# A change to a kernel

A Trainium2 kernel in raw Bass. Each change is traced through the code before it is run; then its result is given, and at the end why.

## The inputs

From the reference program:

~~~python
kernel_name = 'mk_gnn_resnorm_d4_gnn_r64_9af2a5'
~~~

The reference program's inputs, by name, type and shape:

~~~text
x: float32 [10000, 512]
src: int32 [2500]
dst: int32 [2500]
edge_attr_20: float32 [2500, 20]
edge_attr_4: float32 [2500, 4]
edge_attr_64: float32 [2500, 64]
edge_weight: float32 [2500]
L0_gnn_W1: float32 [1088, 512]
L0_gnn_b1: float32 [512]
L0_gnn_W2: float32 [512, 512]
L0_gnn_b2: float32 [512]
L0_gnn_W3: float32 [1024, 512]
L0_gnn_b3: float32 [512]
L0_gnn_W4: float32 [512, 512]
L0_gnn_b4: float32 [512]
L0_gnn_gamma: float32 [512]
L0_gnn_beta: float32 [512]
L1_gnn_W_l: float32 [512, 512]
L1_gnn_b_l: float32 [512]
L1_gnn_W_r: float32 [512, 512]
L1_gnn_gamma: float32 [512]
L1_gnn_beta: float32 [512]
L2_gnn_w_in2f_s: float32 [128, 32]
L2_gnn_w_in2f_v: float32 [128, 32]
L2_gnn_W1: float32 [20, 32]
L2_gnn_b1: float32 [32]
L2_gnn_W2: float32 [32, 192]
L2_gnn_b2: float32 [192]
L2_gnn_w_f2o1_s: float32 [64, 128]
L2_gnn_w_f2o1_v: float32 [64, 128]
L2_gnn_w_f2o2_s: float32 [128, 128]
L2_gnn_w_f2o2_v: float32 [128, 128]
L3_gnn_W: float32 [512, 1536]
~~~

## The kernel

This version passes the check below. Parts that the changes do not touch are left out, as marked.

~~~python
from contextlib import ExitStack, contextmanager
import numpy as np
import concourse.bass as bass
from concourse import mybir
F32 = mybir.dt.float32
I32 = mybir.dt.int32
ALU = mybir.AluOpType
ACT = mybir.ActivationFunctionType
AX_X = mybir.AxisListType.X
P = 128
N = 10000
D = 512
KB = D // P
E = 2500
EDGE_TILES = -(-E // P)
LAST_START = E - P
OVERLAP = (EDGE_TILES - 1) * P - LAST_START
ROWS = 10240
NODE_TILES = ROWS // P
LAST_VALID_TILE = N // P
GROUP = 4
GROUPS = EDGE_TILES // GROUP
EDGE64, EDGE20 = 64, 20
F = 32
B = 128
HEADS = 8
HD = D // HEADS
ATT = D + HEADS
LN_EPS = 1e-5
# ... lines 30 to 35 stand in the diff
MISH_ONE = 10.0
class Shared:
    pass
def at_rows(index_column):
    return bass.IndirectOffsetOnAxis(ap=index_column, axis=0)
def message_phase(nc, k):
    with phase(nc, "m_") as (sb, ps, sem), ExitStack() as ctx:
        w1 = sb("w1", [P, 2 * KB, D])
        w1a = sb("w1a", [EDGE64, D])
        w2 = sb("w2", [P, KB, D])
        w3b = sb("w3b", [P, KB, D])
        bias = sb("bias", [P, 2, KB])
        attrT = [sb(f"attrT{i}", [EDGE64, D]) for i in range(2)]
        x_in = sb("x_in", [P, 2, 2, D])
        xT = sb("xT", [P, 2, 2, KB, D])
        hidT = [sb("hid1T", [P, 2, KB, D]), sb("hid2T", [P, 2, KB, D])]
        h = sb("h", [P, 2, D])
        low = sb("low", [P, 2, D])
        den = sb("den", [P, 2, D])
        msg = sb("msg", [P, 2, D])
        tile_sum = sb("tile_sum", [P, 2, D])
        p_T = [ps(f"p_T{i}", [P, D]) for i in range(2)]
        p_H = [ps(f"p_H{i}", [P, D]) for i in range(3)]
        p_F = ps("p_F", [P, D])
        p_C = ps("p_C", [P, D])
# ... lines 61 to 74 left out
        y4, cut = sb("y4", [P, EDGE_TILES, 4]), sb("cut", [P, EDGE_TILES])
# ... lines 76 to 99 left out
        STEPS = CHUNKS // GROUPS
# ... lines 101 to 104 left out
        def _(sp):
# ... lines 106 to 134 left out
        def _(pool):
# ... lines 136 to 151 left out
            def scatter(n):
# ... lines 153 to 158 left out
                pool.indirect_dma_start(
                    k.sum0[:, :], at_rows(k.unique[:, 1, n:n + 1]),
                    tile_sum[:, n % 2, :], None, compute_op=ALU.add).then_inc(scattered, 16)
# ... lines 162 to 176 left out
        def _(pe):
# ... lines 178 to 212 left out
            for layer, g, q in slots:
                if g < GROUPS:
# ... lines 215 to 218 left out
                    cols = slice(q * P, (q + 1) * P)
# ... lines 220 to 256 left out
        def _(act):
# ... lines 258 to 278 left out
            def filter_logarithms(g):
                act.wait_ge(pos_done, g + 1)
                for i, (out, in_, func, bias, scale) in enumerate((
# ... lines 282 to 286 left out
                    nc.scalar.activation(out[:, :], in_, func, bias=bias, scale=scale).then_inc(act_h, 1)
# ... lines 288 to 291 left out
            for i, b in enumerate((k.L0_b1, k.L0_b2)):
                for q in range(KB):
                    act.dma_start(bias[:, i, q:q + 1], b[q * P:(q + 1) * P].rearrange("(p a) -> p a", a=1)
# ... lines 295 to 303 left out
            for layer, g, q in slots:
                if g < GROUPS:
# ... lines 306 to 311 left out
                    nc.scalar.activation(den[:, c % 2, :], den[:, c % 2, :], ACT.Square, bias=1.0
                                         ).then_inc(den_done, 1)
                    act.wait_ge(den_done, 3 * c + 1)
                    nc.scalar.activation(den[:, c % 2, :], den[:, c % 2, :], ACT.Ln, bias=1.0).then_inc(den_done, 1)
# ... lines 316 to 329 left out
        def _(dve):
# ... lines 331 to 346 left out
            def compare(s, same):
# ... lines 348 to 352 left out
                for g in range(GROUPS):
                    tiles = slice(g * GROUP, (g + 1) * GROUP)
# ... lines 355 to 361 left out
                step(nc.vector.tensor_tensor(unique_f[:, s, :], unique_f[:, s, :], col_f[:, s, :], ALU.add))
# ... lines 363 to 366 left out
            def count(n):
                t, part = n // PARTS, n % PARTS
                step(nc.vector.tensor_scalar(counted[:, :], row_i[:, part * (E // PARTS):(part + 1) * (E // PARTS)],
                                             col_f[:, 1, t:t + 1], None, ALU.is_equal, ALU.add,
                                             accum_out=degree[:, part, t:t + 1]))
            def filter_positive(g):
# ... lines 373 to 375 left out
                nc.vector.tensor_scalar(hT[0:F, :], p_F[0:F, :], b1e[:, 0:1], 0.0, ALU.add, ALU.max
                                        ).then_inc(pos_done, 1)
            def filter_softplus(g):
                dve.wait_ge(pos_done, g + 1)
                dve.wait_ge(act_h, 3 * g + 3)
                nc.vector.scalar_tensor_tensor(out=hT[0:F, :], in0=mag[:, :], scalar=-LOG2,
                                               in1=hT[0:F, :], op0=ALU.add, op1=ALU.add).then_inc(h20_done, 1)
# ... lines 383 to 411 left out
            for layer, g, q in slots:
                if g < GROUPS:
# ... lines 414 to 417 left out
                    nc.vector.tensor_scalar(h[:, c % 2, :], p_H[c % 3][:, :], -2.0 if layer else 1.0,
                                            bias[:, layer, q:q + 1], ALU.mult, ALU.add).then_inc(h_done, 1)
# ... lines 420 to 428 left out
                    for _ in range(COUNTS[c % STEPS]):
                        count(counts)
# ... lines 431 to 439 left out
            for part in range(1, PARTS):
                step(nc.vector.tensor_tensor(degree[:, 0, :], degree[:, 0, :], degree[:, part, :], ALU.add))
# ... lines 442 to 446 left out
def phase(nc, prefix):
    sems = []
    with ExitStack() as ctx:
        def sem(name):
            sems.append(nc.alloc_semaphore(prefix + name))
            return sems[-1]
        yield (lambda name, shape, dt=F32: ctx.enter_context(nc.sbuf_tensor(prefix + name, shape, dt)),
               lambda name, shape: ctx.enter_context(nc.psum_tensor(prefix + name, shape, F32)), sem)
    nc.clear_and_free_semaphores(sems)
    nc.all_engine_barrier()
def row_scale(pool, k, var, mean, tmp, rstd, shift, done, base, norms=1):
    factor, add = (1.0, LN_EPS) if norms == 1 else (1.0 + LN_EPS + LN_EPS ** 2, LN_EPS ** 3)
    nc = k.nc
    pool.sem_inc(k.passed_pool, 1)
    nc.gpsimd.tensor_scalar(tmp, var, factor, add, ALU.mult, ALU.add).then_inc(done, 1)
# ... lines 462 to 466 left out
def dense_phase(nc, k):
    k.state = nc.dram_tensor("state", [ROWS, STATE], F32).ap()
    k.aw_rows = nc.dram_tensor("aw_rows", [EDGE_TILES, P * HEADS], F32).ap()
    with phase(nc, "d_") as (sb, ps, sem), ExitStack() as ctx:
        two = lambda name, shape=(P, D): [sb(f"{name}{i}", list(shape)) for i in range(2)]
        xT, x, z, h, low, den, u, uT = (two("xT", (P, KB, P)), two("x"), two("z"), two("h"),
                                        two("low"), two("den"), two("u"), two("uT", (P, KB, P)))
        xb, y, yn, yg, xbeta, zz, x1, x1T, p_row, p_sq = (
            two("xb"), two("y"), two("yn"), two("yg"), two("xbeta"), two("zz"), two("x1"),
            two("x1T", (P, KB, P)), two("p"), two("psq"))
        stats, mv, small = two("stats", (P, 2, 6)), two("mv", (P, 2, 2)), two("small", (P, 2, 4))
# ... lines 478 to 486 left out
        o_done, xb_done, y_done, st_done, mv_done, sc_done, yn_done, xbeta_done, yg_done, zz_done = (
            sem(n) for n in ("o", "xb", "y", "st", "mv", "sc", "yn", "xbeta", "yg", "zz"))
        st2_done, mv2_done, sc2_done, x1_done, x1_turned, x1T_done, p_done, row_done, sq_done, acc_done = (
            sem(n) for n in ("st2", "mv2", "sc2", "x1", "x1_turned", "x1T", "pp", "row", "sq", "acc"))
# ... lines 491 to 507 left out
        def rows(table, i):
            return table[bass.ds(i * P, P), :]
        block = ctx.enter_context(nc.Block())
        @block.sync
        def _(sp):
            def load(i, b):
# ... lines 514 to 519 left out
                sp.dma_start(z[b][:, :], rows(k.sum0, i)).then_inc(z_in[b], 16)
            def load_x(i, b):
# ... lines 522 to 524 left out
                sp.dma_start(x[b][:, :], rows(k.x, i)).then_inc(x_in[b], 16)
            sp.wait_ge(filled, 2)
            def store_x1(i, b):
                sp.wait_ge(x1_done, i + 1)
                sp.dma_start(rows(k.x1, i), x1[b][:, :]).then_inc(x1_out[b], 16)
            def store_p(i, b):
                sp.wait_ge(row_done, i + 1)
                sp.dma_start(rows(k.p, i), p_row[b][:, :]).then_inc(p_out[b], 16)
            def fill(i, b):
                sp.dma_start(rows(k.sum2, i), empty[:, 0:8 * F]).then_inc(tables_set, 16)
                sp.dma_start(rows(k.state, i), empty[:, :]).then_inc(tables_set, 16)
# ... lines 536 to 541 left out
        def _(pe):
# ... lines 543 to 547 left out
            def transposes(out, row, done):
                for c in range(KB):
                    last = nc.tensor.transpose(out[:, c * P:(c + 1) * P], row[:, c * P:(c + 1) * P], k.ident[:, :])
# ... lines 551 to 553 left out
            def turn_x1(i, b):
# ... lines 555 to 557 left out
                transposes(p_xT, x1[b], x1_turned)
# ... lines 559 to 585 left out
        def _(act):
            first = lambda i: isinstance(i, int) and i < 2
            nc.scalar.preload_act_table_set(ACT_SET)
            for out, row in ((b4_row, k.L0_b4), (gamma_row, k.L0_gamma), (beta_row, k.L0_beta)):
                act.dma_start(out[:, :], row.rearrange("(a n) -> a n", a=1).to_broadcast([P, D])).then_inc(rows_in, 16)
# ... lines 591 to 598 left out
            def normalise_y(i, b):
# ... lines 600 to 602 left out
                nc.scalar.activation(yn[b][:, :], y[b][:, :], ACT.Identity, bias=small[b][:, 0, 2:3],
# ... lines 604 to 610 left out
            def denominator(i, b):
# ... lines 612 to 616 left out
                nc.scalar.activation(den[b][:, :], den[b][:, :], ACT.Square, bias=1.0).then_inc(den_done, 1)
                act.wait_ge(den_done, 3 * i + 1)
                nc.scalar.activation(den[b][:, :], den[b][:, :], ACT.Ln, bias=1.0).then_inc(den_done, 1)
                act.wait_ge(den_done, 3 * i + 2)
                nc.scalar.activation(den[b][:, :], den[b][:, :], ACT.Exp, scale=-1.0).then_inc(den_done, 1)
            def normalise_x1(i, b):
# ... lines 623 to 626 left out
                nc.scalar.activation(x1[b][:, :], zz[b][:, :], ACT.Identity, bias=small[b][:, 1, 2:3],
# ... lines 628 to 638 left out
        def _(dve):
            first = lambda i: isinstance(i, int) and i < 2
            def residual(i, b):
# ... lines 642 to 645 left out
                nc.vector.tensor_tensor(y[b][:, :], p_o[b][:, :], xb[b][:, :], ALU.add).then_inc(y_done, 1)
                dve.wait_ge(y_done, i + 1)
                nc.vector.bn_stats(stats[b][:, 0, :], y[b][:, :]).then_inc(st_done, 1)
# ... lines 649 to 652 left out
                nc.vector.bn_aggr(mv[b][:, 0, :], stats[b][:, 0, :]).then_inc(mv_done, 1)
            def accumulate(i, b):
# ... lines 655 to 661 left out
                for s, part in enumerate((p_row, p_sq)):
                    if valid:
                        nc.vector.tensor_tensor(k.column_acc[0:valid, s, :], k.column_acc[0:valid, s, :],
                                                part[b][0:valid, :], ALU.add).then_inc(acc_done, 1)
            def hidden(i, b):
# ... lines 667 to 670 left out
                nc.vector.tensor_tensor(h[b][:, :], p_h[b][:, :], z[b][:, :], ALU.add).then_inc(h_done, 1)
# ... lines 672 to 675 left out
            def second_norm(i, b):
# ... lines 677 to 680 left out
                nc.vector.tensor_tensor(zz[b][:, :], yg[b][:, :], xbeta[b][:, :], ALU.add).then_inc(zz_done, 1)
                dve.wait_ge(zz_done, i + 1)
                nc.vector.bn_stats(stats[b][:, 1, :], zz[b][:, :]).then_inc(st2_done, 1)
# ... lines 684 to 687 left out
                nc.vector.bn_aggr(mv[b][:, 1, :], stats[b][:, 1, :]).then_inc(mv2_done, 1)
# ... lines 689 to 698 left out
        def _(pool):
# ... lines 700 to 703 left out
            def add_beta(i, b):
# ... lines 705 to 707 left out
                nc.gpsimd.tensor_tensor(xbeta[b][:, :], x[b][:, :], beta_row[:, :], ALU.add).then_inc(xbeta_done, 1)
# ... lines 709 to 714 left out
            def add_b4(i, b):
# ... lines 716 to 718 left out
                nc.gpsimd.tensor_tensor(xb[b][:, :], x[b][:, :], b4_row[:, :], ALU.add).then_inc(xb_done, 1)
# ... lines 720 to 731 left out
def aggregate_phase(nc, k):
    with phase(nc, "a_") as (sb, ps, sem), ExitStack() as ctx:
# ... lines 734 to 749 left out
        def _(sp):
# ... lines 751 to 754 left out
        def _(pool):
            for t in range(EDGE_TILES):
                if t >= 4:
                    pool.wait_ge(x_in[t % 4], 16 * (t // 4))
                pool.indirect_dma_start(k.src_rows_sb[:, t, :], None, k.x1[:, :], at_rows(k.index[:, 0, t:t + 1])
# ... lines 760 to 763 left out
            for t in range(EDGE_TILES):
# ... lines 765 to 767 left out
                pool.indirect_dma_start(k.p[:, :], at_rows(k.unique[:, 1, t:t + 1]), tile_sum[:, t, :], None,
                                        compute_op=ALU.add).then_inc(scattered, 16)
# ... lines 770 to 778 left out
        def _(pe):
# ... lines 780 to 815 left out
        def _(act):
# ... lines 817 to 842 left out
        def _(dve):
            count = [0]
            def correct(part, rows, factor):
                if count[0] >= 2:
                    dve.wait_ge(corrected, count[0] - 1)
                nc.vector.scalar_tensor_tensor(out=k.column_acc[:, part, :], in0=rows, scalar=factor,
                                               in1=k.column_acc[:, part, :], op0=ALU.mult, op1=ALU.add
                                               ).then_inc(corrected, 1)
                count[0] += 1
# ... lines 852 to 867 left out
            def step(ins):
                n[0] += 1
                ins.then_inc(fin, 1)
                dve.wait_ge(fin, n[0])
            step(nc.vector.tensor_scalar(mean[:, :], p_sum[:, :], 1.0 / N, None, ALU.mult))
            step(nc.vector.tensor_tensor(tmp[:, :], mean[:, :], mean[:, :], ALU.mult))
            step(nc.vector.scalar_tensor_tensor(out=var[:, :], in0=p_sq[:, :], scalar=1.0 / N, in1=tmp[:, :],
                                                op0=ALU.mult, op1=ALU.subtract))
            step(nc.vector.tensor_scalar(var[:, :], var[:, :], 0.0, LN_EPS, ALU.max, ALU.add))
            ident = k.ident[:, :].rearrange("p (a f) -> p a f", a=1).to_broadcast([P, KB, P])
            tmp3 = tmp[:, :].rearrange("p (c f) -> p c f", c=KB)
            step(nc.vector.tensor_tensor(tmp3, var[:, :].rearrange("p (c f) -> p c f", c=KB), ident, ALU.mult))
            step(nc.vector.tensor_reduce(compact[:, :], tmp3, AX_X, ALU.add))
            dve.wait_ge(power_done, 1)
            nc.vector.tensor_tensor(diag[:, :].rearrange("p (c f) -> p c f", c=KB), ident,
                                    power[:, :].rearrange("p (c a) -> p c a", a=1).to_broadcast([P, KB, P]),
                                    ALU.mult).then_inc(diag_done, 1)
            dve.wait_ge(power_spread, 1)
            step(nc.vector.tensor_tensor(k.bn_scale[:, :], p_T[0][:, :], gamma[:, :], ALU.mult))
            step(nc.vector.tensor_tensor(mean[:, :], mean[:, :], bl[:, :], ALU.add))
            step(nc.vector.tensor_tensor(mean[:, :], bl[:, :], mean[:, :], ALU.subtract))
            step(nc.vector.tensor_tensor(mean[:, :], mean[:, :], k.bn_scale[:, :], ALU.mult))
            step(nc.vector.tensor_tensor(k.bn_shift[:, :], mean[:, :], beta[:, :], ALU.add))
def tail_buffers(nc, k):
    k.tail = ExitStack()
# ... lines 893 to 909 stand in the diff
def reciprocal_deviation(nc, k, act, var, neg_mean, rstd, shift, done, base, norms=1):
    n = var.shape[-1]
    col = 0 if norms == 1 else 1
    nc.scalar.activation(rstd, var, ACT.Ln, bias=k.eps[:, col:col + 1], scale=norm_factors(norms)[0]).then_inc(done, 1)
    act.wait_ge(done, base + 1)
    nc.scalar.activation(rstd, rstd, ACT.Exp, scale=-0.5).then_inc(done, 1)
    act.wait_ge(done, base + 2)
    for i in range(n):
        nc.scalar.activation(shift[:, i:i + 1], neg_mean[:, i:i + 1], ACT.Copy, scale=rstd[:, i:i + 1]).then_inc(done, 1)
    act.wait_ge(done, base + 2 + n)
def plain_plan(steps):
# ... lines 921 to 971 stand in the diff
    with phase(nc, "e_") as (sb, ps, sem), ExitStack() as ctx:
        T = EDGE_TILES
        ws, wv = sb("ws", [P, F]), sb("wv", [P, F])
        other = [sb(f"other{i}", [P, D]) for i in range(4)]
        a, y = ([sb(f"{n}{i}", [P, 2, D]) for i in range(2)] for n in ("a", "y"))
        featT = [sb(f"featT{i}", [P, D]) for i in range(2)]
        stats, mv = ([sb(f"{n}{i}", [P, 2, w]) for i in range(2)] for n, w in (("stats", 6), ("mv", 2)))
        neg, rstd, shift = ([sb(f"{n}{i}", [P, 2]) for i in range(2)] for n in ("neg", "rstd", "shift"))
        edge, part, tile_sum = ([sb(f"{n}{i}", [P, w]) for i in range(2)]
                                for n, w in (("edge", 8 * F), ("part", 3 * F), ("tile_sum", 8 * F)))
        p_T, p_F, p_S = ([ps(f"p_{n}{i}", [P, D]) for i in range(2)] for n in "TFS")
        w_in = sem("w_in")
        other_in = [sem(f"other_in{i}") for i in range(4)]
        dst_scaled, src_scaled, shifted, leaky, y_done, st, mv_done, ready, sc, x2_done = (
            sem(n) for n in ("dst_scaled", "src_scaled", "shifted", "leaky", "y", "st", "mv", "ready", "sc", "x2"))
        turned, turned_out, feat, s_part, v_part, dot, edge_done, s_done, s_out, scattered = (
            sem(n) for n in ("turned", "turned_out", "feat", "s_part", "v_part", "dot", "edge", "s_done", "s_out", "scat"))
        def rows_of(u):
            return (k.dst_rows_sb, k.src_rows_sb)[u % 2][:, u // 2, :]
        def x1_of(u):
            return other[u % 4][:, :] if u % 2 == 0 else rows_of(u)
        block = ctx.enter_context(nc.Block())
        @block.sync
        def _(sp):
            sp.dma_start(ws[:, :], k.L2_ws).then_inc(w_in, 16)
            sp.dma_start(wv[:, :], k.L2_wv).then_inc(w_in, 16)
        @block.gpsimd
        def _(pool):
            def gather(u):
# ... lines 1001 to 1005 left out
                table, side = (k.x1, 1) if u % 2 == 0 else (k.p, 0)
                pool.indirect_dma_start(other[u % 4][:, :], None, table[:, :],
                                        at_rows(k.index[:, side, u // 2:u // 2 + 1])).then_inc(other_in[u % 4], 16)
            def scatter(t):
# ... lines 1010 to 1012 left out
                pool.indirect_dma_start(k.sum2[:, :], at_rows(k.unique[:, 0, t:t + 1]), tile_sum[t % 2][:, :], None,
                                        compute_op=ALU.add).then_inc(scattered, 16)
# ... lines 1015 to 1025 left out
        def _(dve):
            wide = lambda row: row[:, :].rearrange("p (a d) -> p a d", a=1).to_broadcast([P, 2, D])
            def norm(t):
# ... lines 1029 to 1031 left out
                nc.vector.tensor_tensor(a[b][:, 0, :], rows_of(2 * t), k.bn_scale[:, :], ALU.mult).then_inc(dst_scaled, 1)
                u = 2 * t + 1
                dve.wait_ge(other_in[u % 4], 16 * (u // 4 + 1))
                nc.vector.tensor_tensor(a[b][:, 1, :], other[u % 4][:, :], k.bn_scale[:, :], ALU.mult
# ... lines 1036 to 1038 left out
                nc.vector.tensor_tensor(a[b][:, :, :], a[b][:, :, :], wide(k.bn_shift), ALU.add).then_inc(shifted, 1)
                dve.wait_ge(shifted, t + 1)
                nc.vector.scalar_tensor_tensor(out=a[b][:, :, :], in0=a[b][:, :, :], scalar=0.01, in1=a[b][:, :, :],
                                               op0=ALU.mult, op1=ALU.max).then_inc(leaky, 1)
                dve.wait_ge(leaky, t + 1)
                if t >= 2:
                    dve.wait_ge(x2_done, 2 * t - 2)
                for s in range(2):
# ... lines 1047 to 1049 left out
                    nc.vector.scalar_tensor_tensor(out=y[b][:, s, :], in0=x1_of(u), scalar=2.0, in1=a[b][:, s, :],
                                                   op0=ALU.mult, op1=ALU.add).then_inc(y_done, 1)
                for s in range(2):
                    dve.wait_ge(y_done, 2 * t + s + 1)
                    nc.vector.bn_stats(stats[b][:, s, :], y[b][:, s, :]).then_inc(st, 1)
                for s in range(2):
                    dve.wait_ge(st, 2 * t + s + 1)
                    nc.vector.bn_aggr(mv[b][:, s, :], stats[b][:, s, :]).then_inc(mv_done, 1)
                dve.wait_ge(mv_done, 2 * t + 2)
                nc.vector.tensor_scalar(neg[b][:, :], mv[b][:, :, 0], -1.0, None, ALU.mult).then_inc(ready, 1)
            def message(t):
# ... lines 1061 to 1077 left out
                nc.vector.tensor_reduce(e4[:, 0, 1, :], part[b][:, :].rearrange("p (c f) -> p f c", c=3), AX_X,
                                        ALU.add).then_inc(edge_done, 1)
# ... lines 1080 to 1085 left out
        def _(act):
            def x2_rows(t):
                b = t % 2
                act.wait_ge(ready, t + 1)
                reciprocal_deviation(nc, k, act, mv[b][:, :, 1], neg[b], rstd[b][:, :], shift[b], sc, 4 * t)
                for s in range(2):
                    nc.scalar.activation(rows_of(2 * t + s), y[b][:, s, :], ACT.Identity, bias=shift[b][:, s:s + 1],
# ... lines 1093 to 1112 left out
        def _(pe):
# ... lines 1114 to 1150 left out
def values_phase(nc, k):
    with phase(nc, "f_") as (sb, ps, sem), ExitStack() as ctx:
        T, AHEAD, STEPS = EDGE_TILES, 6, EDGE_TILES + 4
# ... lines 1154 to 1175 left out
        w_in, w2_scaled = sem("w_in"), sem("w2_scaled")
        sums_in = [sem(f"sums_in{i}") for i in range(AHEAD)]
        turned, turned_out, first_done, first_out, logs_done, pos_done, ssp_done, second_done, y_done = (
            sem(n) for n in ("turned", "turned_out", "first", "first_out", "logs", "pos", "ssp", "second", "y"))
        st, mv_done, ready, sc, x3_done = (sem(n) for n in ("st", "mv", "ready", "sc", "x3"))
        q_done, q_out, k_done, prod_done, aw_done, aw_out, spread_in, away_done, cand_done, top_done, less_done = (
            sem(n) for n in ("q_done", "q_out", "k_done", "prod", "aw", "aw_out", "spread_in", "away", "cand", "top",
                             "less"))
        weighed, v_done, vw_done, s_done, old_in, new_top, fall_done, factors, scaled, part_done, merged, gone = (
            sem(n) for n in ("weighed", "v_done", "vw", "s_done", "old_in", "new_top", "fall", "factors", "scaled",
                             "part", "merged", "gone"))
        HERE = plain_plan(STEPS)
        def rows_of(t, s):
            return (k.src_rows_sb, k.dst_rows_sb)[s][:, t, :]
        def state_parts(buf):
            return buf[:, 0:ATT].rearrange("p (h f) -> p h f", h=HEADS)
        def turn_number(step, place):
            before = 0
            for i in range(step):
                before += 2 * (0 <= i - 2 < T) + 2 * (i < T)
            if place >= 2:
                return before + 2 * (0 <= step - 2 < T) + place - 2
            return before + place
        block = ctx.enter_context(nc.Block())
        @block.sync
# ... lines 1201 to 1217 stand in the diff
                    sp.dma_start(k.aw_rows[t, :].rearrange("(h p) -> p h", h=HEADS), k.scores[:, t, :]
                                 ).then_inc(aw_out, 16)
                    sp.wait_ge(aw_out, 16 * (t + 1))
                    if t:
# ... lines 1222 to 1234 stand in the diff
            for b in range(2):
                sp.wait_ge(k.pair_gone[b], 16 * (PAIRS // 2))
        @block.gpsimd
        def _(pool):
            def gather_sums(u):
                if u >= AHEAD:
                    n = turn_number((u - AHEAD) // 2, 2 + u % 2)
                    pool.wait_ge(turned, n + 1)
                pool.indirect_dma_start(sums[u % AHEAD][:, :], None, k.sum2[:, :],
                                        at_rows(k.index[:, u % 2, u // 2:u // 2 + 1])).then_inc(sums_in[u % AHEAD], 16)
            def gather_state(t):
                if t:
                    pool.wait_ge(gone, 16 * t)
                pool.indirect_dma_start(old[t % 2][:, 0:STATE], None, k.state[:, :],
                                        at_rows(k.index[:, 0, t:t + 1])).then_inc(old_in, 16)
            def scatter_state(t):
                pool.wait_ge(merged, t + 1)
                pool.indirect_dma_start(k.state[:, :], at_rows(k.unique[:, 0, t:t + 1]), new[:, :], None
                                        ).then_inc(gone, 16)
# ... lines 1254 to 1259 stand in the diff
                        gather_sums(u)
                t = step - 4
                if 0 <= t < T:
# ... lines 1263 to 1268 stand in the diff
            def turn_sums(t, s):
                u, n = 2 * t + s, turn_number(t, 2 + s)
                pe.wait_ge(sums_in[u % AHEAD], 16 * (u // AHEAD + 1))
                if n >= 2:
                    pe.wait_ge(turned_out, n - 1)
                for c in range(4):
                    last = nc.tensor.transpose(p_T[n % 2][0:2 * F, c * P:(c + 1) * P],
                                               sums[u % AHEAD][:, c * 2 * F:(c + 1) * 2 * F], k.ident[:, :])
                last.then_inc(turned, 1)
            def turn_x3(t, s):
                n = turn_number(t + 2, s)
                pe.wait_ge(x3_done, 2 * t + s + 1)
                if n >= 2:
                    pe.wait_ge(turned_out, n - 1)
                for c in range(KB):
                    last = nc.tensor.transpose(p_T[n % 2][:, c * P:(c + 1) * P],
                                               rows_of(t, s)[:, c * P:(c + 1) * P], k.ident[:, :])
                last.then_inc(turned, 1)
            def first(t, s):
                u = 2 * t + s
                pe.wait_ge(turned_out, turn_number(t, 2 + s) + 1)
                if u:
                    pe.wait_ge(first_out, u)
                nc.tensor.matmul(p_O[:, 0:P], w1s[:, :], sumT[s][:, 0, :], start=True, stop=True)
                nc.tensor.matmul(p_O[:, P:D], w1v[:, :], sumT[s][:, 1:4, :].rearrange("k c n -> k (c n)"),
# ... lines 1294 to 1328 left out
            def tile_sums(t):
# ... lines 1330 to 1333 left out
                for half in range(2):
                    hs = slice(half * HEADS // 2, (half + 1) * HEADS // 2)
# ... lines 1336 to 1366 left out
        def _(act):
# ... lines 1368 to 1390 left out
            def logarithms(t):
# ... lines 1392 to 1398 left out
                nc.scalar.activation(logs[:, :, :], logs[:, :, :], ACT.Ln, bias=1.0).then_inc(logs_done, 1)
# ... lines 1400 to 1404 left out
            def x3_rows(t):
                b = t % 2
                act.wait_ge(ready, t + 1)
                reciprocal_deviation(nc, k, act, mv[b][:, :, 1], neg[b], rstd[b][:, :], shift[b], sc, 4 * t)
                for s in range(2):
                    nc.scalar.activation(rows_of(t, s), y[b][:, s, :], ACT.Identity, bias=shift[b][:, s:s + 1],
# ... lines 1411 to 1416 left out
            def away_from(t):
# ... lines 1418 to 1420 left out
                nc.scalar.activation(away[:, :], same, ACT.Copy, bias=-BIG, scale=BIG).then_inc(away_done, 1)
            def weights(t):
                act.wait_ge(less_done, t + 1)
                if t:
                    act.wait_ge(s_done, t)
                nc.scalar.activation(both[:, :, HD], less[:, :], ACT.Exp).then_inc(weighed, 1)
            def state_factors(t):
                act.wait_ge(fall_done, t + 1)
                if t:
                    act.wait_ge(part_done, t)
                nc.scalar.activation(factor[:, :, :], fall[:, :, :], ACT.Exp).then_inc(factors, 1)
            nc.scalar.preload_act_table_set(ACT_SET)
            pair = 0
            for step in range(STEPS + 1):
                a, b, c, d, e = step, step - 1, step - 2, step - 3, step - 4
                late = HERE[step - 1] if step else 0
                if 0 <= d < T:
                    away_from(d)
                if 0 <= b < T:
                    second_product_out(b, 0)
                if 0 <= c < T:
                    x3_turned_out(c, 0)
                    x3_turned_out(c, 1)
                if 0 <= e < T:
                    state_factors(e)
                if 0 <= b < T:
# ... lines 1447 to 1453 stand in the diff
                    query_out(c)
                if a < T:
                    first_product_out(a, 0)
                    sums_turned_out(a, 1)
                if 0 <= d < T:
                    weights(d)
                if 0 <= b < T:
                    x3_rows(b)
# ... lines 1462 to 1468 stand in the diff
        def _(dve):
            def softplus(t):
                dve.wait_ge(logs_done, 3 * t + 3)
                if t:
                    dve.wait_ge(ssp_done, t)
                half = outT[t % 2][:, :, 0:B]
                nc.vector.tensor_scalar(pos[:, :, :], half, 0.0, None, ALU.max).then_inc(pos_done, 1)
                dve.wait_ge(pos_done, t + 1)
                nc.vector.scalar_tensor_tensor(out=half, in0=logs[:, :, :], scalar=-LOG2, in1=pos[:, :, :],
                                               op0=ALU.add, op1=ALU.add).then_inc(ssp_done, 1)
            def moments(t, s):
                b = t % 2
                dve.wait_ge(y_done, 2 * t + s + 1)
                nc.vector.bn_stats(stats[b][:, s, :], y[b][:, s, :]).then_inc(st, 1)
                dve.wait_ge(st, 2 * t + s + 1)
                if t >= 2:
                    dve.wait_ge(sc, 4 * t - 4)
                nc.vector.bn_aggr(mv[b][:, s, :], stats[b][:, s, :]).then_inc(mv_done, 1)
                if s:
                    dve.wait_ge(mv_done, 2 * t + 2)
                    nc.vector.tensor_scalar(neg[b][:, :], mv[b][:, :, 0], -1.0, None, ALU.mult).then_inc(ready, 1)
            def scores(t):
                dve.wait_ge(k_done, t + 1)
                dve.wait_ge(q_out, t + 1)
                if t:
# ... lines 1494 to 1496 left out
                nc.vector.tensor_reduce(k.scores[:, t, :], prod[:, :].rearrange("p (h f) -> p h f", h=HEADS), AX_X,
                                        ALU.add).then_inc(aw_done, 1)
            def tile_maximum(t):
# ... lines 1500 to 1504 left out
                nc.vector.tensor_tensor(cand[:, :, :], spread[:, :, :],
                                        away[:, :].rearrange("p (a e) -> p a e", a=1).to_broadcast([P, HEADS, P]),
                                        ALU.add).then_inc(cand_done, 1)
# ... lines 1508 to 1524 left out
                buf, top = old[t % 2], new[:, ATT:STATE]
                dve.wait_ge(old_in, 16 * (t + 1))
                dve.wait_ge(top_done, t + 1)
                nc.vector.tensor_tensor(top, buf[:, ATT:STATE], buf[:, STATE:STATE + HEADS], ALU.max
                                        ).then_inc(new_top, 1)
                dve.wait_ge(new_top, t + 1)
                if t:
                    dve.wait_ge(factors, t)
                nc.vector.tensor_tensor(fall[:, :, :], buf[:, ATT:STATE + HEADS].rearrange("p (a h) -> p a h", a=2),
                                        top.rearrange("p (a h) -> p a h", a=1).to_broadcast([P, 2, HEADS]),
                                        ALU.subtract).then_inc(fall_done, 1)
            def merge(t):
                wide = lambda i: factor[:, i, :].rearrange("p (h a) -> p h a", a=1).to_broadcast([P, HEADS, HD + 1])
                dve.wait_ge(factors, t + 1)
                dve.wait_ge(s_done, t + 1)
                nc.vector.tensor_tensor(state_parts(new), state_parts(old[t % 2]), wide(0), ALU.mult
                                        ).then_inc(scaled, 1)
                if t:
                    dve.wait_ge(merged, t)
                nc.vector.tensor_tensor(
                    part[:, :, :].rearrange("p (a h) f -> p a h f", a=2),
                    p_S[:, :, 0:ATT // 2].rearrange("p a (h f) -> p a h f", h=HEADS // 2),
                    wide(1).rearrange("p (a h) f -> p a h f", a=2), ALU.mult).then_inc(part_done, 1)
                dve.wait_ge(scaled, t + 1)
                dve.wait_ge(part_done, t + 1)
                nc.vector.tensor_tensor(state_parts(new), state_parts(new), part[:, :, :], ALU.add).then_inc(merged, 1)
# ... lines 1551 to 1556 stand in the diff
                if 0 <= d < T:
                    scores(d)
                if 0 <= e < T:
                    new_maximum(e)
                if 0 <= b < T:
                    moments(b, 0)
                if 0 <= e < T:
                    merge(e)
                if 0 <= b < T:
# ... lines 1566 to 1583 stand in the diff
        G, BUFS = T // 2, 3
        sums = [sb(f"sums{i}", [P, 2, STATE]) for i in range(BUFS)]
        inv = [sb(f"inv{i}", [P, 2, HEADS]) for i in range(2)]
        y, out = ([sb(f"{n}{i}", [P, 2, D]) for i in range(2)] for n in ("y", "out"))
        stats, mv = ([sb(f"{n}{i}", [P, 2, w]) for i in range(2)] for n, w in (("stats", 6), ("mv", 2)))
        neg, rstd, shift = ([sb(f"{n}{i}", [P, 2]) for i in range(2)] for n in ("neg", "rstd", "shift"))
        sums_in = [sem(f"sums_in{i}") for i in range(BUFS)]
        inv_done, att, y_done, st, mv_done, ready, sc, out_done, gone = (
            sem(n) for n in ("inv", "att", "y", "st", "mv", "ready", "sc", "out", "gone"))
        block = ctx.enter_context(nc.Block())
        @block.gpsimd
        def _(pool):
            def gather(g):
                if g >= BUFS:
                    pool.wait_ge(att, 2 * (g - BUFS + 1))
                for s in range(2):
                    pool.indirect_dma_start(sums[g % BUFS][:, s, :], None, k.state[:, :],
                                            at_rows(k.index[:, 0, 2 * g + s:2 * g + s + 1])
                                            ).then_inc(sums_in[g % BUFS], 16)
            def scatter(g):
                for s in range(2):
                    t = 2 * g + s
                    pool.wait_ge(out_done, t + 1)
                    if t:
                        pool.wait_ge(gone, 16 * t)
                    pool.indirect_dma_start(k.out[:, :], at_rows(k.unique[:, 0, t:t + 1]), out[g % 2][:, s, :], None
                                            ).then_inc(gone, 16)
# ... lines 1611 to 1616 left out
            pool.wait_ge(gone, 16 * T)
        @block.vector
        def _(dve):
            for g in range(G):
# ... lines 1621 to 1636 left out
                nc.vector.tensor_tensor(y[b][:, :, :], y[b][:, :, :], k.src_rows_sb[:, 2 * g:2 * g + 2, :], ALU.add
                                        ).then_inc(y_done, 1)
                dve.wait_ge(y_done, g + 1)
                for s in range(2):
                    nc.vector.bn_stats(stats[b][:, s, :], y[b][:, s, :]).then_inc(st, 1)
                for s in range(2):
                    dve.wait_ge(st, 2 * g + s + 1)
                    nc.vector.bn_aggr(mv[b][:, s, :], stats[b][:, s, :]).then_inc(mv_done, 1)
                dve.wait_ge(mv_done, 2 * g + 2)
                nc.vector.tensor_scalar(neg[b][:, :], mv[b][:, :, 0], -1.0, None, ALU.mult).then_inc(ready, 1)
        @block.scalar
        def _(act):
            for g in range(G):
                b = g % 2
                act.wait_ge(ready, g + 1)
                reciprocal_deviation(nc, k, act, mv[b][:, :, 1], neg[b], rstd[b][:, :], shift[b], sc, 4 * g)
                if g >= 2:
                    act.wait_ge(gone, 16 * (2 * g - 2))
                for s in range(2):
                    nc.scalar.activation(out[b][:, s, :], y[b][:, s, :], ACT.Identity, bias=shift[b][:, s:s + 1],
                                         scale=rstd[b][:, s:s + 1]).then_inc(out_done, 1)
    k.tail.close()
TABLES = [("sum0", D), ("x1", D), ("p", D), ("sum2", 8 * F), ("sum3", ATT), ("max3", HEADS)]
# ... lines 1660 to 1664 left out
def build(nc, args, out, debug=None):
# ... lines 1666 to 1676 left out
    k.cut = args["edge_weight_t"]
# ... lines 1678 to 1704 left out
    k.sum0, k.x1, k.p, k.sum2, k.sum3, k.max3 = (
        kinds.get(name) if name in kinds else nc.dram_tensor(name, [ROWS, width], F32).ap() for name, width in TABLES)
    with ExitStack() as ctx:
        ctx.enter_context(nc.allow_non_contiguous_dma(reason="bias columns and strided weights"))
        sb = lambda name, shape, dt=F32: ctx.enter_context(nc.sbuf_tensor(name, shape, dt))
        sem = lambda name: ctx.enter_context(nc.semaphore(name))
# ... lines 1711 to 1724 left out
        k.bn_scale, k.bn_shift = sb("bn_scale", [P, D]), sb("bn_shift", [P, D])
# ... lines 1726 to 1731 left out
        k.plain_p_rows, k.plain_x1_rows, k.plain_y_rows, k.plain_small = (
            [sb(f"plain_{n}{i}", [P, w]) for i in range(PLAIN_BUFS)]
            for n, w in (("p", D), ("x1", D), ("y", D), ("small", 4)))
        k.plain_p_in, k.plain_x1_in, k.plain_gone = (
            [sem(f"plain_{n}{i}") for i in range(PLAIN_BUFS)] for n in ("p_in", "x1_in", "gone"))
        k.plain_scaled, k.plain_shifted, k.plain_leaky, k.plain_y, k.plain_st, k.plain_mv_done, k.plain_sc, k.plain_out = (
            sem("plain_" + n) for n in ("scaled", "shifted", "leaky", "y_done", "st", "mv_done", "sc", "out"))
# ... lines 1739 to 1775 left out
~~~

## The check

Each version is built for the chip and then run in the instruction-level simulator with its race detector on. The run must end, and the outputs must be finite and agree with the reference within bounds. A version can fail by a data race, a semaphore race, a deadlock, NaN or inf, wrong values, a read of memory that it has not written, or a refusal by the build. The simulator fills memory that was never written with NaN and refuses most reads of bytes that still belong to an earlier tile.

## Change 1, to the kernel above

~~~diff
--- before.py
+++ after.py
@@ -30,6 +30,7 @@
 PLAIN_BUFS = 0
 PAIRS = NODE_TILES // 2
 STATE = ATT + HEADS
+PAIR_BUFS = 4
 LOG2 = 0.6931471805599453
 BIG = 3.0e38
 ACT_SET = "natural_log_exp_and_others"
@@ -893,17 +894,18 @@
     sb = lambda name, shape: k.tail.enter_context(nc.sbuf_tensor("pair_" + name, shape, F32, side="right"))
     sem = lambda name: k.tail.enter_context(nc.semaphore("pair_" + name))
     two = lambda name, shape: [sb(f"{name}{i}", shape) for i in range(2)]
-    k.pair_p, k.pair_x1, k.pair_rows = (two(n, [P, 2, D]) for n in ("p", "x1", "rows"))
+    k.pair_p, k.pair_rows = [sb(f"p{i}", [P, 2, D]) for i in range(PAIR_BUFS)], two("rows", [P, 2, D])
     k.pair_stats, k.pair_mv = two("stats", [P, 2, 6]), two("mv", [P, 2, 2])
     k.pair_neg, k.pair_rstd, k.pair_shift = (two(n, [P, 2]) for n in ("neg", "rstd", "shift"))
     k.eps = sb("eps", [P, 2])
     k.eps_set = sem("eps_set")
-    k.pair_p_in, k.pair_x1_in, k.pair_gone = (
-        [sem(f"{n}{i}") for i in range(2)] for n in ("p_in", "x1_in", "gone"))
-    k.pair_scaled, k.pair_shifted, k.pair_leaky, k.pair_y, k.pair_st, k.pair_moments, k.pair_ready, k.pair_sc, k.pair_out = (
-        sem(n) for n in ("scaled", "shifted", "leaky", "y", "st", "moments", "ready", "sc", "out"))
+    k.pair_p_in, k.pair_y, k.pair_gone = (
+        [sem(f"{n}{i}") for i in range(count)] for n, count in (("p_in", PAIR_BUFS), ("y", PAIR_BUFS), ("gone", 2)))
+    k.halved = sem("halved")
+    k.pair_scaled, k.pair_shifted, k.pair_leaky, k.pair_st, k.pair_moments, k.pair_ready, k.pair_sc, k.pair_out = (
+        sem(n) for n in ("scaled", "shifted", "leaky", "st", "moments", "ready", "sc", "out"))
 def norm_factors(norms):
-    return (1.0, LN_EPS) if norms == 1 else (1.0 + LN_EPS + LN_EPS ** 2, LN_EPS ** 3)
+    return (1.0, LN_EPS) if norms == 1 else (1.0 + LN_EPS + LN_EPS ** 2, LN_EPS ** 3 / 4)
 def set_eps(nc, k, pool):
     nc.gpsimd.memset(k.eps[:, 0:1], norm_factors(1)[1]).then_inc(k.eps_set, 1)
     nc.gpsimd.memset(k.eps[:, 1:2], norm_factors(3)[1]).then_inc(k.eps_set, 1)
@@ -921,51 +923,56 @@
     plan = [3, 3, 2, 2] + [2 - i % 2 for i in range(steps - 4)]
     assert sum(plan) == PAIRS
     return plan
+def pair_rows_of(table, j):
+    return table[j * 2 * P:(j + 1) * 2 * P, :].rearrange("(p a) d -> p a d", a=2)
 def pair_load(nc, k, sp, j):
-    b, rows = j % 2, slice(j * 2 * P, (j + 1) * 2 * P)
-    if j >= 2:
-        sp.wait_ge(k.pair_y, j - 1)
-    sp.dma_start(k.pair_p[b][:, :, :], k.p[rows, :].rearrange("(p a) d -> p a d", a=2)).then_inc(k.pair_p_in[b], 16)
-    sp.dma_start(k.pair_x1[b][:, :, :], k.x1[rows, :].rearrange("(p a) d -> p a d", a=2)).then_inc(k.pair_x1_in[b], 16)
+    b = j % PAIR_BUFS
+    if j >= PAIR_BUFS:
+        sp.wait_ge(k.pair_out, 2 * (j - PAIR_BUFS + 1))
+    sp.dma_start(k.pair_p[b][:, :, :], pair_rows_of(k.p, j)).then_inc(k.pair_p_in[b], 16)
 def pair_store(nc, k, sp, j):
-    b, rows = j % 2, slice(j * 2 * P, (j + 1) * 2 * P)
     sp.wait_ge(k.pair_out, 2 * (j + 1))
-    sp.dma_start(k.out[rows, :].rearrange("(p a) d -> p a d", a=2), k.pair_rows[b][:, :, :]).then_inc(k.pair_gone[b], 16)
+    sp.dma_start(pair_rows_of(k.out, j), k.pair_rows[j % 2][:, :, :]).then_inc(k.pair_gone[j % 2], 16)
+def halve_norm(nc, k, dve):
+    for row in (k.bn_scale, k.bn_shift):
+        nc.vector.tensor_scalar(row[:, :], row[:, :], 0.5, None, ALU.mult).then_inc(k.halved, 1)
+    dve.wait_ge(k.halved, 2)
 def pair_leaky(nc, k, dve, j):
-    b = j % 2
+    b = j % PAIR_BUFS
     a = k.pair_p[b][:, :, :]
     wide = lambda row: row[:, :].rearrange("p (a d) -> p a d", a=1).to_broadcast([P, 2, D])
-    dve.wait_ge(k.pair_p_in[b], 16 * (j // 2 + 1))
+    dve.wait_ge(k.pair_p_in[b], 16 * (j // PAIR_BUFS + 1))
     nc.vector.tensor_tensor(a, a, wide(k.bn_scale), ALU.mult).then_inc(k.pair_scaled, 1)
     dve.wait_ge(k.pair_scaled, j + 1)
     nc.vector.tensor_tensor(a, a, wide(k.bn_shift), ALU.add).then_inc(k.pair_shifted, 1)
     dve.wait_ge(k.pair_shifted, j + 1)
     nc.vector.scalar_tensor_tensor(out=a, in0=a, scalar=0.01, in1=a, op0=ALU.mult, op1=ALU.max
                                    ).then_inc(k.pair_leaky, 1)
+def pair_residual(nc, k, pool, j):
+    b = j % PAIR_BUFS
+    pool.wait_ge(k.pair_leaky, j + 1)
+    nc.gpsimd.dma_start(k.pair_p[b][:, :, :], pair_rows_of(k.x1, j), accum_op=ALU.add).then_inc(k.pair_y[b], 16)
 def pair_moments(nc, k, dve, j):
-    b = j % 2
-    dve.wait_ge(k.pair_leaky, j + 1)
-    dve.wait_ge(k.pair_x1_in[b], 16 * (j // 2 + 1))
+    b, c = j % PAIR_BUFS, j % 2
+    dve.wait_ge(k.pair_y[b], 16 * (j // PAIR_BUFS + 1))
     if j >= 2:
-        dve.wait_ge(k.pair_gone[b], 16 * (j // 2))
-    nc.vector.scalar_tensor_tensor(out=k.pair_rows[b][:, :, :], in0=k.pair_x1[b][:, :, :], scalar=2.0,
-                                   in1=k.pair_p[b][:, :, :], op0=ALU.mult, op1=ALU.add).then_inc(k.pair_y, 1)
-    dve.wait_ge(k.pair_y, j + 1)
+        dve.wait_ge(k.pair_out, 2 * j - 2)
     for s in range(2):
-        nc.vector.bn_stats(k.pair_stats[b][:, s, :], k.pair_rows[b][:, s, :]).then_inc(k.pair_st, 1)
+        nc.vector.bn_stats(k.pair_stats[c][:, s, :], k.pair_p[b][:, s, :]).then_inc(k.pair_st, 1)
     for s in range(2):
         dve.wait_ge(k.pair_st, 2 * j + s + 1)
-        nc.vector.bn_aggr(k.pair_mv[b][:, s, :], k.pair_stats[b][:, s, :]).then_inc(k.pair_moments, 1)
+        nc.vector.bn_aggr(k.pair_mv[c][:, s, :], k.pair_stats[c][:, s, :]).then_inc(k.pair_moments, 1)
     dve.wait_ge(k.pair_moments, 2 * j + 2)
-    nc.vector.tensor_scalar(k.pair_neg[b][:, :], k.pair_mv[b][:, :, 0], -1.0, None, ALU.mult).then_inc(k.pair_ready, 1)
+    nc.vector.tensor_scalar(k.pair_neg[c][:, :], k.pair_mv[c][:, :, 0], -1.0, None, ALU.mult).then_inc(k.pair_ready, 1)
 def pair_normalise(nc, k, act, j):
     b = j % 2
     act.wait_ge(k.pair_ready, j + 1)
     reciprocal_deviation(nc, k, act, k.pair_mv[b][:, :, 1], k.pair_neg[b], k.pair_rstd[b][:, :], k.pair_shift[b],
                          k.pair_sc, 4 * j, norms=3)
+    if j >= 2:
+        act.wait_ge(k.pair_gone[b], 16 * (j // 2))
     for s in range(2):
-        row = k.pair_rows[b][:, s, :]
-        nc.scalar.activation(row, row, ACT.Identity, bias=k.pair_shift[b][:, s:s + 1],
+        nc.scalar.activation(k.pair_rows[b][:, s, :], k.pair_p[j % PAIR_BUFS][:, s, :], ACT.Identity, bias=k.pair_shift[b][:, s:s + 1],
                              scale=k.pair_rstd[b][:, s:s + 1]).then_inc(k.pair_out, 1)
 def edge_rows_phase(nc, k):
     tail_buffers(nc, k)
@@ -1201,17 +1208,12 @@
         def _(sp):
             for out, w in ((w1s, k.L2_o1s), (w1v, k.L2_o1v), (w2s, k.L2_o2s), (w2v, k.L2_o2v)):
                 sp.dma_start(out[:, :], w).then_inc(w_in, 16)
-            pair_load(nc, k, sp, 0)
-            pair_load(nc, k, sp, 1)
+            for j in range(PAIR_BUFS):
+                pair_load(nc, k, sp, j)
             sp.dma_start(k.wqk, k.L3_W[:, 0:2 * D].rearrange("(c p) n -> p c n", p=P)).then_inc(k.wqk_in, 16)
             sp.dma_start(k.wv[:, :, :], k.L3_W[:, 2 * D:3 * D].rearrange("(c p) n -> p c n", p=P)).then_inc(k.wqk_in, 16)
             pair = 0
             for step in range(STEPS):
-                here = HERE[step - 1] if step else 0
-                if here > 2:
-                    for j in range(pair, pair + here):
-                        pair_load(nc, k, sp, j + 2)
-                        pair_store(nc, k, sp, j)
                 t = step - 3
                 if 0 <= t < T:
                     sp.wait_ge(aw_done, t + 1)
@@ -1222,13 +1224,12 @@
                         sp.wait_ge(cand_done, t)
                     sp.dma_start(spread[:, :, :].rearrange("p h e -> p (h e)"),
                                  k.aw_rows[t:t + 1, :].to_broadcast([P, P * HEADS])).then_inc(spread_in, 16)
-                if here <= 2:
-                    for j in range(pair, pair + here):
-                        if j + 2 < PAIRS:
-                            pair_load(nc, k, sp, j + 2)
-                    for j in range(pair, pair + here):
+                if step >= 2:
+                    for j in range(pair, pair + HERE[step - 2]):
                         pair_store(nc, k, sp, j)
-                pair += here
+                        if j + PAIR_BUFS < PAIRS:
+                            pair_load(nc, k, sp, j + PAIR_BUFS)
+                    pair += HERE[step - 2]
             while pair < PAIRS:
                 pair_store(nc, k, sp, pair)
                 pair += 1
@@ -1254,6 +1255,7 @@
             for u in range(AHEAD):
                 gather_sums(u)
             gather_state(0)
+            pair = 0
             for step in range(STEPS):
                 for u in (2 * step + AHEAD, 2 * step + AHEAD + 1):
                     if u < 2 * T:
@@ -1263,6 +1265,9 @@
                     scatter_state(t)
                     if t + 1 < T:
                         gather_state(t + 1)
+                for j in range(pair, pair + HERE[step]):
+                    pair_residual(nc, k, pool, j)
+                pair += HERE[step]
             pool.wait_ge(gone, 16 * T)
         @block.tensor
         def _(pe):
@@ -1447,7 +1452,7 @@
                     second_product_out(b, 1)
                 if a < T:
                     sums_turned_out(a, 0)
-                for _ in range(max(late - 1, min(late, 1))):
+                for _ in range(late - 1):
                     pair_normalise(nc, k, act, pair)
                     pair += 1
                 if 0 <= c < T:
@@ -1462,7 +1467,7 @@
                 if a < T:
                     first_product_out(a, 1)
                     logarithms(a)
-                if late > 1:
+                if late:
                     pair_normalise(nc, k, act, pair)
                     pair += 1
         @block.vector
@@ -1551,6 +1556,7 @@
             dve.wait_ge(w_in, 64)
             nc.vector.tensor_scalar(w2s[:, :], w2s[:, :], float(B) ** -0.5, None, ALU.mult).then_inc(w2_scaled, 1)
             nc.vector.tensor_scalar(w2v[:, :], w2v[:, :], float(B) ** -0.5, None, ALU.mult).then_inc(w2_scaled, 1)
+            halve_norm(nc, k, dve)
             pair = 0
             for step in range(STEPS):
                 a, b, c, d, e = step, step - 1, step - 2, step - 3, step - 4
@@ -1566,18 +1572,18 @@
                     moments(b, 1)
                 if 0 <= d < T:
                     tile_maximum(d)
-                if HERE[step]:
-                    pair_leaky(nc, k, dve, pair)
+                if pair:
+                    pair_moments(nc, k, dve, pair - 1)
+                pair_leaky(nc, k, dve, pair)
                 if 0 <= d < T:
                     weigh_values(d)
-                if HERE[step]:
-                    pair_moments(nc, k, dve, pair)
                 if a < T:
                     softplus(a)
                 for j in range(pair + 1, pair + HERE[step]):
+                    pair_moments(nc, k, dve, j - 1)
                     pair_leaky(nc, k, dve, j)
-                    pair_moments(nc, k, dve, j)
                 pair += HERE[step]
+            pair_moments(nc, k, dve, PAIRS - 1)
 def attended_rows_phase(nc, k):
     with phase(nc, "o_") as (sb, ps, sem), ExitStack() as ctx:
         T = EDGE_TILES
~~~

### Trace

1. The hunks in order.
 - Constants: `PAIR_BUFS = 4`.
 - `tail_buffers`: `pair_p` becomes four [P, 2, D] tiles and `pair_x1` goes. `pair_y` becomes four DMA semaphores, and `k.halved` is new.
 - `norm_factors`: the norms=3 constant becomes `LN_EPS ** 3 / 4`.
 - Pair helpers: `pair_load` uses slot j % 4 and waits on `pair_out`. `halve_norm` is new. `pair_residual` is new, an accumulating DMA of x1 into `pair_p`. `pair_moments` reads `pair_p`. `pair_normalise` goes from `pair_p` to `pair_rows` and waits on `pair_gone`.
 - SP: four loads up front; the `here > 2` block before the score traffic is removed; stores and loads of group `HERE[step - 2]` follow it.
 - Pool: residuals of `HERE[step]` at the end of each step.
 - ACT: one normalise at the end of a step, late - 1 in the middle.
 - DVE: `halve_norm` before the loop, moments one pair behind leaky, a last moments after the loop.

2. Space. Before: p, x1 and rows, two tiles each, 6 × 4 KiB = 24 KiB per partition. After: 4 + 2 tiles of 4 KiB = 24 KiB. No growth.

3. Arithmetic. Does halving keep the result? The old y is 2·x1 + leaky(v); the new one is x1 + leaky(v/2), exactly half, since leaky is homogeneous. The variance is a quarter, so factor·var/4 + eps³/4 is a quarter of the old sum, and rstd doubles. The output is unchanged. `halve_norm` changes `bn_scale` and `bn_shift` in place. Their full values are read by `norm(t)` in the edge phase, and `phase` ends with `nc.all_engine_barrier()`. `dve.wait_ge(k.halved, 2)` covers both writes before `pair_leaky`. Closed.

4. The accumulating DMA. Is `nc.gpsimd.dma_start(..., accum_op=ALU.add)` on a legal engine? The Trainium skill's DMA page ties per-element accumulation to SWDGE, issued from GpSimd, which this is. The same page warns that nothing holds the destination between its read and its write. Other accesses to `pair_p[b]`:
 - leaky: ordered by `pool.wait_ge(k.pair_leaky, j + 1)`, whose increment also follows the two earlier DVE writes.
 - `bn_stats`: ordered by `dve.wait_ge(k.pair_y[b], 16 * (j // PAIR_BUFS + 1))`, the full count.
 - ACT's read: follows `pair_ready`, after those moments.
 - The next load of the slot: waits `pair_out >= 2 * (j - 3)`, ACT's last read.
 Both `p_in` and `pair_y` are per slot, so no two DMAs in flight share one. Closed.

5. Reuse of the two-deep tiles. `pair_mv[c]` and `pair_neg[c]` are rewritten for j after `pair_out >= 2j - 2`, which is ACT finished with pair j - 2. `rstd` and `shift` are rewritten after `pair_ready`, hence after that same wait. `pair_rows[b]` is rewritten after `pair_gone[b] >= 16 * (j // 2)`; for j = 4 that is 32, stores 0 and 2. Closed.

6. The plan. STEPS = 20 + 4 = 24. HERE = 3, 3, 2, 2, then 2, 1 ten times: 10 + 30 = 40 = PAIRS. Groups: step 0 has pairs 0–2, step 1 has 3–5, step 2 has 6–7, step 3 has 8–9. Every entry is at least 1, so the unconditional `pair_leaky(pair)` is valid.

7. SP by hand. Loads 0–3 go out before the loop. Steps 0 and 1 do nothing: t is negative and `step >= 2` is false. Step 2: t = -1, so only group `HERE[0]`: store 0, load 4 (`pair_out >= 2`), store 1, load 5, store 2, load 6 (`pair_out >= 6`). Step 3: t = 0, so `sp.wait_ge(aw_done, t + 1)` comes first, then the `aw_rows` and `spread` DMAs. Only after them does group `HERE[1]` run: store 3, load 7, store 4, load 8, store 5, load 9. So load 7 lies behind `aw_done >= 1`.

8. DVE by hand, steps 0 and 1.
 - Step 0: leaky 0, softplus 0, moments 0, leaky 1, moments 1, leaky 2. Loads 0–2 are present, and Pool's residuals 0–2 follow each leaky.
 - Step 1: moments 2 needs `pair_out >= 2`, from normalise 0, in the middle of ACT step 1. Then leaky 3, softplus 1, moments 3 (`pair_out >= 4`), leaky 4 (load 4, SP step 2), moments 4 (`pair_out >= 6`, normalise 2 at the end of ACT step 1) and leaky 5 (load 5). Normalises 2 and 3 need stores 0 and 1, both in SP step 2. No cycle in these printed waits.

9. DVE step 2, pair = 6, HERE[2] = 2.
 - Moments 5 needs `pair_out >= 8`, normalise 3, in the middle of ACT step 2.
 - Leaky 6 needs load 6, which SP step 2 issues.
 - After softplus 2, `for j in range(pair + 1, pair + HERE[step])` runs with j = 7: moments 6 (`pair_out >= 10`, normalise 4, also in the middle of ACT step 2), then leaky 7.
 - Leaky 7 waits `k.pair_p_in[3] >= 16 * (7 // 4 + 1)` = 32. Load 3 gave 16; load 7 must give the other 16.

10. Can load 7 arrive? By step 7 it needs `aw_done >= 1`. That increment is on the `tensor_reduce` into `k.scores[:, t, :]` in `scores(t)`, called by DVE under `if 0 <= d < T: scores(d)` with d = step - 3. So `scores(0)` is in DVE step 3, after leaky 7 in DVE's own instruction stream. DVE waits for load 7; SP, before issuing load 7, waits for a score that DVE computes after leaky 7. The cycle is closed.

11. Is there a way out? Could another instruction raise `aw_done`? The only printed increment is the one in `scores`. Could another queue issue load 7? `pair_load` is called only by SP, in the four-load prologue (0–3) and at j + 4, which gives 7 only for j = 3, a member of group `HERE[1]`. Could timing change it? Both waits stand in program order on one engine each, so no schedule avoids them. The removed `if here > 2` block had issued the loads and stores of three-pair groups ahead of the `aw_done` wait, so the before version did not tie these loads to the score.

12. A second edge of the same kind: normalise 5, at the end of ACT step 2, needs `pair_gone[1] >= 32`, which is store 3, also in SP step 3 behind `aw_done`. It stalls with the rest, but leaky 7 alone already closes the cycle.

13. Remaining places. Every load to 39 has an issuing j ≤ 35 inside SP's loop, which covers pairs 0–36; the tail stores 37–39. The final waits of 16 · 20 on `pair_gone` match 20 stores per slot. Pool's `pool.wait_ge(k.pair_leaky, j + 1)` simply stalls at j = 7 too.

14. Weighing. The accumulating DMA, the slot reuse and the halved norm are ordered and consistent in the printed lines. The one certain fault is the SP–DVE cycle at pair 7, reached early and independent of timing. No race or unwritten read appears ahead of it. Forecast: the run does not end; DVE stops at `pair_p_in[3] >= 32` and SP at `aw_done >= 1`.

Verdict before the run: it deadlocks (chance of passing: 3 in 100).

### Result

The version deadlocked.

~~~text
DeadlockException: Deadlock detected!
simulate(): machine quiescent with 31 timeline(s) still parked — deadlock:
  core 0 I-11015: parked on SemWait { wait: SyncWait { sync_type: semaphore, id: 110, ant_name: Some("pair_p_in3"), wait_mode: sem_ge_imm, wait_value: Some(32), wait_reg: None }, receive_overhead_ns: 7 }
  core 0 I-7367: parked on SemWait { wait: SyncWait { sync_type: semaphore, id: 161, ant_name: Some("f_aw"), wait_mode: sem_ge_imm, wait_value: Some(1), wait_reg: None }, receive_overhead_ns: 0 }
  core 0 I-7669: parked on SemWait { wait: SyncWait { sync_type: semaphore, id: 120, ant_name: Some("pair_leaky"), wait_mode: sem_ge_imm, wait_value: Some(8), wait_reg: None }, receive_overhead_ns: 8 }
  core 0 I-8135: parked on SemWait { wait: SyncWait { sync_type: semaphore, id: 151, ant_name: Some("f_y"), wait_mode: sem_ge_imm, wait_value: Some(5), wait_reg: None }, receive_overhead_ns: 29 }
[cut]
~~~

## Trying a fix

Steps 7 to 11 found this fault. `pair_p_in3` parked at 32 is leaky 7 on DVE; `f_aw` parked at 1 is SP ahead of load 7; `pair_leaky` at 8 is Pool's residual 7. The printed message is cut. Stores and loads must precede SP's score wait; moving the group also frees store 3.

~~~diff
--- before.py
+++ after.py
@@ -1215,4 +1215,10 @@
             pair = 0
             for step in range(STEPS):
+                if step >= 2:
+                    for j in range(pair, pair + HERE[step - 2]):
+                        pair_store(nc, k, sp, j)
+                        if j + PAIR_BUFS < PAIRS:
+                            pair_load(nc, k, sp, j + PAIR_BUFS)
+                    pair += HERE[step - 2]
                 t = step - 3
                 if 0 <= t < T:
@@ -1225,10 +1231,4 @@
                     sp.dma_start(spread[:, :, :].rearrange("p h e -> p (h e)"),
                                  k.aw_rows[t:t + 1, :].to_broadcast([P, P * HEADS])).then_inc(spread_in, 16)
-                if step >= 2:
-                    for j in range(pair, pair + HERE[step - 2]):
-                        pair_store(nc, k, sp, j)
-                        if j + PAIR_BUFS < PAIRS:
-                            pair_load(nc, k, sp, j + PAIR_BUFS)
-                    pair += HERE[step - 2]
             while pair < PAIRS:
                 pair_store(nc, k, sp, pair)
~~~

SP step s now waits only for normalises that ACT issues by step s - 1, fed by moments that DVE issues by step s - 1. The score and spread traffic that follows is first needed in DVE step s, so no printed wait closes a cycle. Counts, slots and space stay the same. The risk is a dependency in left-out lines, or a race or wrong value at later pairs that the early deadlock hid; neither shows in the printed lines. Chance of passing: 87 in 100.

The patched version passed the check.

The run confirms that the cycle is gone; the patched version was not run on a chip. The patch cures the fault but orders more than it needs: "Stores and loads must precede" holds for load 7 of group `HERE[1]`, and by the printed waits putting only three-pair groups first would do, which was not run. Later score traffic gives up going ahead of stores and loads. "waits only for normalises" is false of a whole SP step, which also waits on `aw_done`, `aw_out` and `cand_done`.

## Why change 1 failed

A queue runs in program order, so a load that another engine needs before it can produce a result must not stand behind a wait for that result. The order comes from the code: the change moved the group `HERE[1]` from SP step 2, which makes no score wait, to SP step 3, which makes the first one, and put it behind that wait. It kept no block that puts three-pair groups ahead.

A chip would hang too: the cycle is in the code, and the Trainium skill's hang page names unsatisfiable semaphore waits as a cause (not run).

The trace in hindsight. The forecast was right. Steps 7, 9 and 10 decided it, and the stalled Pool residual of step 13 showed as well. The second edge of step 12, store 3 behind the score wait, has gone from the patched version, where store 3 goes out in SP step 3 ahead of that wait. The result does not settle the slot-reuse closures of steps 4 and 5 on a chip; the patched version keeps those lines and passed the simulator. Step 11 says "only printed increment", since parts of the phase are left out; the parked `f_aw` wait supports it. The `here > 2` block that step 11 credits ran only in SP steps 1 and 2, where t is negative and no score wait is made, so its place in the step did not keep the earlier version free of the cycle; the shift from `HERE[step - 1]` to `HERE[step - 2]` made that place matter.

To carry over. When loads or stores are moved later on a queue that also waits for another engine's result, check for each group that the engine producing that result does not need one of those transfers, directly or through another engine, earlier in its own program order. Here only the group `HERE[1]` failed this check.
